# A change to a kernel

A Trainium2 kernel in Tile for eight cores. Each change is traced through the code before it is run; then its result is given, and at the end why.

## The reference

~~~python
import numpy as np
import jax
import jax.numpy as jnp
def _softmax(x, axis=-1):
    return jax.nn.softmax(x, axis=axis)
def _gelu(x):
    return jax.nn.gelu(x, approximate=True)
def _silu(x):
    return jax.nn.silu(x)
def _sigmoid(x):
    return jax.nn.sigmoid(x)
def _layernorm(x, axis=-1, eps=1e-05):
    m = jnp.mean(x, axis=axis, keepdims=True)
    v = jnp.var(x, axis=axis, keepdims=True)
    return (x - m) / jnp.sqrt(v + eps)
def _scatter_add(tgt, idx, src, axis=0):
    return tgt.at[idx].add(src)
def _segment_sum(src, seg, n):
    return jax.ops.segment_sum(src, seg, n)
kernel_name = 'mk_cond_seq_d1_seqx_r4_319652'
def setup_float32(seed: int=0):
    np.random.seed(seed)
    _w = jnp.asarray
    def _rec_inputs():
        import jax
        import jax.numpy as jnp
        _rk = jax.random.key(0)
        x = -0.0002928 + 1 * jax.random.normal(jax.random.fold_in(_rk, 1), (2, 1024, 256), jnp.float32)
        _lenS = 1024 - jax.random.randint(jax.random.fold_in(_rk, 7), (2,), 0, max(1, 1024 // 4) + 1, jnp.int32)
        _lenS2 = 1024 - jax.random.randint(jax.random.fold_in(_rk, 8), (2,), 0, max(1, 1024 // 4) + 1, jnp.int32)
        cond_1024 = 0.000887014 + 1.03683 * jax.random.normal(jax.random.fold_in(_rk, 11), (2, 256), jnp.float32)
        return (x, cond_1024)
    x, cond_1024 = _rec_inputs()
    def _L0_cond_setup():
        import math
        import jax, jax.numpy as jnp
        import numpy as np
        D_MODEL = 256
        N_HEADS = 16
        FFN_DIM = 1024
        EPS = 1e-05
        def _layernorm(x, w, b):
            mu = jnp.mean(x, axis=-1, keepdims=True)
            var = jnp.var(x, axis=-1, keepdims=True)
            return (x - mu) * jax.lax.rsqrt(var + EPS) * w + b
        def _modulate(x, shift, scale):
            return x * (1.0 + scale[:, None, :]) + shift[:, None, :]
        key = jax.random.key(0)
        ks = jax.random.split(key, 16)
        B, S, D, F = (2, 512, D_MODEL, FFN_DIM)
        s = 0.02
        return {'x': jax.random.normal(ks[0], (B, S, D), jnp.float32), 't_emb': jax.random.normal(ks[1], (B, D), jnp.float32), 'ln1_w': jnp.ones((D,), jnp.float32), 'ln1_b': jnp.zeros((D,), jnp.float32), 'ln2_w': jnp.ones((D,), jnp.float32), 'ln2_b': jnp.zeros((D,), jnp.float32), 'wq': jax.random.normal(ks[2], (D, D), jnp.float32) * s, 'bq': jnp.zeros((D,), jnp.float32), 'wk': jax.random.normal(ks[3], (D, D), jnp.float32) * s, 'bk': jnp.zeros((D,), jnp.float32), 'wv': jax.random.normal(ks[4], (D, D), jnp.float32) * s, 'bv': jnp.zeros((D,), jnp.float32), 'wo': jax.random.normal(ks[5], (D, D), jnp.float32) * s, 'bo': jnp.zeros((D,), jnp.float32), 'wt_attn': jax.random.normal(ks[6], (D, 2 * D), jnp.float32) * s, 'bt_attn': jnp.zeros((2 * D,), jnp.float32), 'wt_ffn': jax.random.normal(ks[7], (D, 2 * D), jnp.float32) * s, 'bt_ffn': jnp.zeros((2 * D,), jnp.float32), 'w1': jax.random.normal(ks[8], (D, F), jnp.float32) * s, 'b1': jnp.zeros((F,), jnp.float32), 'w2': jax.random.normal(ks[9], (F, D), jnp.float32) * s, 'b2': jnp.zeros((D,), jnp.float32)}
    _L0_cond_all = _L0_cond_setup()
    _L0_cond_in = {k: v for k, v in _L0_cond_all.items() if k in ('ln1_w', 'ln1_b', 'ln2_w', 'ln2_b', 'wq', 'bq', 'wk', 'bk', 'wv', 'bv', 'wo', 'bo', 'wt_attn', 'bt_attn', 'wt_ffn', 'bt_ffn', 'w1', 'b1', 'w2', 'b2')}
    del _L0_cond_all
    return {'x': x, 'cond_1024': cond_1024, 'L0_cond_ln1_w': _L0_cond_in['ln1_w'], 'L0_cond_ln1_b': _L0_cond_in['ln1_b'], 'L0_cond_ln2_w': _L0_cond_in['ln2_w'], 'L0_cond_ln2_b': _L0_cond_in['ln2_b'], 'L0_cond_wq': _L0_cond_in['wq'], 'L0_cond_bq': _L0_cond_in['bq'], 'L0_cond_wk': _L0_cond_in['wk'], 'L0_cond_bk': _L0_cond_in['bk'], 'L0_cond_wv': _L0_cond_in['wv'], 'L0_cond_bv': _L0_cond_in['bv'], 'L0_cond_wo': _L0_cond_in['wo'], 'L0_cond_bo': _L0_cond_in['bo'], 'L0_cond_wt_attn': _L0_cond_in['wt_attn'], 'L0_cond_bt_attn': _L0_cond_in['bt_attn'], 'L0_cond_wt_ffn': _L0_cond_in['wt_ffn'], 'L0_cond_bt_ffn': _L0_cond_in['bt_ffn'], 'L0_cond_w1': _L0_cond_in['w1'], 'L0_cond_b1': _L0_cond_in['b1'], 'L0_cond_w2': _L0_cond_in['w2'], 'L0_cond_b2': _L0_cond_in['b2']}
def reference_float32(x, cond_1024, L0_cond_ln1_w, L0_cond_ln1_b, L0_cond_ln2_w, L0_cond_ln2_b, L0_cond_wq, L0_cond_bq, L0_cond_wk, L0_cond_bk, L0_cond_wv, L0_cond_bv, L0_cond_wo, L0_cond_bo, L0_cond_wt_attn, L0_cond_bt_attn, L0_cond_wt_ffn, L0_cond_bt_ffn, L0_cond_w1, L0_cond_b1, L0_cond_w2, L0_cond_b2):
    import jax
    import jax.numpy as jnp
    def _L0_cond_ref(x, t_emb, ln1_w, ln1_b, ln2_w, ln2_b, wq, bq, wk, bk, wv, bv, wo, bo, wt_attn, bt_attn, wt_ffn, bt_ffn, w1, b1, w2, b2):
        import math
        import jax, jax.numpy as jnp
        import numpy as np
        D_MODEL = 256
        N_HEADS = 16
        FFN_DIM = 1024
        EPS = 1e-05
        def _layernorm(x, w, b):
            mu = jnp.mean(x, axis=-1, keepdims=True)
            var = jnp.var(x, axis=-1, keepdims=True)
            return (x - mu) * jax.lax.rsqrt(var + EPS) * w + b
        def _modulate(x, shift, scale):
            return x * (1.0 + scale[:, None, :]) + shift[:, None, :]
        B, S, D = x.shape
        H = N_HEADS
        hd = D // H
        residual = x
        xn = _layernorm(x, ln1_w, ln1_b)
        t_attn = t_emb @ wt_attn + bt_attn
        shift_a, scale_a = jnp.split(t_attn, 2, axis=-1)
        xn = _modulate(xn, shift_a, scale_a)
        q = (xn @ wq + bq).reshape(B, S, H, hd).transpose(0, 2, 1, 3)
        k = (xn @ wk + bk).reshape(B, S, H, hd).transpose(0, 2, 1, 3)
        v = (xn @ wv + bv).reshape(B, S, H, hd).transpose(0, 2, 1, 3)
        scores = jnp.einsum('bhqd,bhkd->bhqk', q, k) / math.sqrt(hd)
        attn = jax.nn.softmax(scores, axis=-1)
        out = jnp.einsum('bhqk,bhkd->bhqd', attn, v)
        out = out.transpose(0, 2, 1, 3).reshape(B, S, D)
        x = residual + (out @ wo + bo)
        residual = x
        xn = _layernorm(x, ln2_w, ln2_b)
        t_ffn = t_emb @ wt_ffn + bt_ffn
        shift_f, scale_f = jnp.split(t_ffn, 2, axis=-1)
        xn = _modulate(xn, shift_f, scale_f)
        h = jax.nn.gelu(xn @ w1 + b1, approximate=False)
        x = residual + (h @ w2 + b2)
        return x
    x = _L0_cond_ref(x, cond_1024, L0_cond_ln1_w, L0_cond_ln1_b, L0_cond_ln2_w, L0_cond_ln2_b, L0_cond_wq, L0_cond_bq, L0_cond_wk, L0_cond_bk, L0_cond_wv, L0_cond_bv, L0_cond_wo, L0_cond_bo, L0_cond_wt_attn, L0_cond_bt_attn, L0_cond_wt_ffn, L0_cond_bt_ffn, L0_cond_w1, L0_cond_b1, L0_cond_w2, L0_cond_b2)
    return x
_drawn_inputs = setup_float32
def setup_float32(seed=0):
    import zlib
    import numpy as np
    out = dict(_drawn_inputs(seed))
    spreads = {'L0_cond_ln1_w': (1.0, 0.6),
     'L0_cond_ln1_b': (0.0, 0.726),
     'L0_cond_ln2_w': (1.0, 0.6),
     'L0_cond_ln2_b': (0.0, 0.73),
     'L0_cond_bq': (0.0, 0.8),
     'L0_cond_bk': (0.0, 0.8),
     'L0_cond_bv': (0.0, 0.271),
     'L0_cond_bo': (0.0, 0.1),
     'L0_cond_bt_attn': (0.0, 0.748),
     'L0_cond_bt_ffn': (0.0, 0.482),
     'L0_cond_b1': (0.0, 0.1),
     'L0_cond_b2': (0.0, 0.1)}
    factors = {'L0_cond_wq': 8.0, 'L0_cond_wk': 8.0}
    for name, (base, spread) in spreads.items():
        noise = np.random.default_rng([zlib.crc32(name.encode()), seed]).standard_normal(out[name].shape)
        drawn = base * np.exp(spread * noise) if base else spread * noise
        out[name] = jnp.asarray(drawn.astype(out[name].dtype))
    for name, factor in factors.items():
        out[name] = (out[name] * factor).astype(out[name].dtype)
    return out
def setup_inputs():
    return {k: jnp.asarray(v).astype(jnp.bfloat16) for k, v in setup_float32(0).items()}
def reference(**inputs):
    out = reference_float32(**{k: v.astype(jnp.float32) for k, v in inputs.items()})
    return jax.tree.map(lambda v: v.astype(jnp.bfloat16), out)
~~~

## The kernel

This version passes the check below.

~~~python
from concourse import bass, mybir, masks
F32 = mybir.dt.float32
BF = mybir.dt.bfloat16
ALU = mybir.AluOpType
ACTF = mybir.ActivationFunctionType
AX = mybir.AxisListType
NG = 6
def input_shard_spec():
    return {
        "x": ("core_a", None, None),
        "cond_1024": ("core_a", None),
    }
def kernel(tc, ins, outs):
    nc = tc.nc
    L = {k[len("L0_cond_"):]: v for k, v in ins.items() if k.startswith("L0_cond_")}
    x, cond, out = ins["x"], ins["cond_1024"], outs[0]
    sp, act, pool, dve, pe = nc.sync, nc.scalar, nc.gpsimd, nc.vector, nc.tensor
    with (
        tc.sbuf_pool(name="const", bufs=1) as cp,
        tc.sbuf_pool(name="work", bufs=2) as wp,
        tc.sbuf_pool(name="pt", bufs=6) as ptp,
        tc.psum_pool(name="psS", bufs=3) as psS,
        tc.psum_pool(name="psT", bufs=3) as psT,
        tc.psum_pool(name="psO", bufs=1) as psO,
    ):
        def bank(p, name, dt=F32):
            return p.tile([128, 512 if dt == F32 else 1024], dt, name=name, tag="S" if p is psS else "T")
        xt = cp.tile([128, 4, 2, 256], BF, name="xt")
        for i in range(2):
            sp.dma_start(
                out=xt[:, 2 * i:2 * i + 2],
                in_=x[0, i * 512:(i + 1) * 512, :].rearrange("(b p t) d -> p b t d", b=2, t=2),
            )
        def cols(eng, ap, n, name):
            t = cp.tile([128, n], BF, name=name)
            eng.dma_start(out=t[:], in_=ap.rearrange("(c p) -> p c", p=128))
            return t
        def wload(eng, ap, kt, f, name):
            t = cp.tile([128, kt, f], BF, name=name)
            eng.dma_start(out=t[:], in_=ap.rearrange("(c p) f -> p c f", p=128))
            return t
        def bcast(eng, ap, name):
            t = cp.tile([128, 256], BF, name=name)
            eng.dma_start(out=t[:], in_=ap.rearrange("(o f) -> o f", o=1).broadcast_to([128, 256]))
            return t
        cT = cols(act, cond[0, :], 2, "cT")
        wta = wload(act, L["wt_attn"], 2, 512, "wta")
        wk = wload(sp, L["wk"], 2, 256, "wk")
        bta = cols(act, L["bt_attn"], 4, "bta")
        l1w = cols(act, L["ln1_w"], 2, "l1w")
        l1b = cols(sp, L["ln1_b"], 2, "l1b")
        wq = wload(sp, L["wq"], 2, 256, "wq")
        bqb = cp.tile([128, NG], BF, name="bqb")
        pool.memset(bqb[:], 0.0)
        for r in range(2):
            act.dma_start(out=bqb[64 * r:64 * r + 48, 0:5], in_=L["bq"][0:240].rearrange("(c p) -> p c", p=48))
            sp.dma_start(out=bqb[64 * r:64 * r + 16, 5:6], in_=L["bq"][240:256].rearrange("(c p) -> p c", p=16))
        wv = wload(sp, L["wv"], 2, 256, "wv")
        pid = sp.partition_id()
        qb = pid % 4
        xr = cp.tile([128, 2, 256], BF, name="xr")
        sp.dma_start(out=xr[:], in_=x[0, bass.ds(qb * 256, 256), :].rearrange("(p t) d -> p t d", t=2))
        wo = wload(sp, L["wo"], 2, 256, "wo")
        bvc = cols(sp, L["bv"], 2, "bvc")
        bo = bcast(sp, L["bo"], "bo")
        b2 = bcast(sp, L["b2"], "b2")
        wtf = wload(sp, L["wt_ffn"], 2, 512, "wtf")
        btf = cols(sp, L["bt_ffn"], 4, "btf")
        l2w = cols(sp, L["ln2_w"], 2, "l2w")
        l2b = cols(sp, L["ln2_b"], 2, "l2b")
        w1 = wload(sp, L["w1"], 2, 1024, "w1")
        b1r = cp.tile([128, 1024], BF, name="b1r")
        w2 = wload(sp, L["w2"], 8, 256, "w2")
        ident = cp.tile([128, 128], BF, name="ident")
        masks.make_identity(nc, ident[:])
        mhalf = cp.tile([128, 4], F32, name="mhalf")
        dve.memset(mhalf[:], -0.5)
        mask1 = cp.tile([128, 3], BF, name="mask1")
        dve.memset(mask1[:], 1.0)
        onecol = cp.tile([128, 1], F32, name="onecol")
        dve.memset(onecol[:], 1.0)
        for r in range(2):
            m = mask1[64 * r:64 * r + 64]
            pool.affine_select(out=m, in_=m, compare_op=ALU.is_ge, fill=0.0, base=0, pattern=[[-16, 3]],
                               channel_multiplier=1)
            pool.affine_select(out=m, in_=m, compare_op=ALU.is_ge, fill=0.0, base=15, pattern=[[16, 3]],
                               channel_multiplier=-1)
            o = onecol[64 * r:64 * r + 64]
            pool.affine_select(out=o, in_=o, compare_op=ALU.is_equal, fill=0.0, base=-48, pattern=[[0, 1]],
                               channel_multiplier=1)
        wkp = cp.tile([128, 2, NG, 64], BF, name="wkp")
        dve.memset(wkp[:], 0.0)
        act.copy(wkp[:, :, 0:5, 0:48], wk[:, :, 0:240].rearrange("p k (g c) -> p k g c", c=48))
        act.copy(wkp[:, :, 5, 0:16], wk[:, :, 240:256])
        wqp = cp.tile([128, 2, NG, 2, 64], BF, name="wqp")
        dve.memset(wqp[:], 0.0)
        for r in range(2):
            e = act.copy if r else pool.tensor_copy
            e(wqp[:, :, 0:5, r, 0:48], wq[:, :, 0:240].rearrange("p k (g c) -> p k g c", c=48))
            e(wqp[:, :, 5, r, 0:16], wq[:, :, 240:256])
        V = cp.tile([128, 8, 16, 17], BF, name="V")
        dve.memset(V[:, :, :, 16:17], 1.0)
        e0 = cp.tile([128, 128], BF, name="e0")
        dve.memset(e0[:], 0.0)
        dve.memset(e0[0:1, :], 1.0)
        dve.memset(b1r[:], 0.0)
        sp.dma_start(out=b1r[0:1, :], in_=L["b1"].rearrange("(o f) -> o f", o=1))
        bqf = cp.tile([128, NG], F32, name="bqf")
        pool.tensor_copy(bqf[:], bqb[:])
        KT = [cp.tile([128, 512], BF, name=f"KT{g}") for g in range(NG)]
        QM = [cp.tile([128, 256], BF, name=f"QM{h}") for h in range(16)]
        def condition(wt, bt, lw, lb, name):
            ps = bank(psT, "ps_c" + name)
            for c in range(4):
                for k in range(2):
                    pe.matmul(ps[:, c:c + 1], lhsT=wt[:, k, c * 128:(c + 1) * 128], rhs=cT[:, k:k + 1],
                              start=(k == 0), stop=(k == 1))
            t = cp.tile([128, 4], F32, name="t" + name)
            dve.tensor_tensor(t[:], ps[:, 0:4], bt[:], op=ALU.add)
            A = cp.tile([128, 2], F32, name="A" + name)
            C = cp.tile([128, 2], F32, name="C" + name)
            dve.scalar_tensor_tensor(A[:], in0=t[:, 2:4], scalar=1.0, in1=lw[:], op0=ALU.add, op1=ALU.mult)
            dve.scalar_tensor_tensor(C[:], in0=t[:, 2:4], scalar=1.0, in1=lb[:], op0=ALU.add, op1=ALU.mult)
            dve.tensor_tensor(C[:], C[:], t[:, 0:2], op=ALU.add)
            return A, C
        def stats(tiles, name):
            n = len(tiles)
            st = wp.tile([128, n, 6], F32, name="st" + name)
            mv = wp.tile([128, n, 2], F32, name="mv" + name)
            for t, s in enumerate(tiles):
                dve.bn_stats(st[:, t], s)
            for t in range(n):
                dve.bn_aggr(mv[:, t], st[:, t])
            ve = wp.tile([128, n], F32, name="ve" + name)
            rs = wp.tile([128, n], F32, name="rs" + name)
            dve.tensor_scalar(ve[:], mv[:, :, 1], 1e-5, None, op0=ALU.add)
            pool.tensor_tensor(rs[:], ve[:], mhalf[:, 0:n], op=ALU.pow)
            return mv, rs
        xnT = cp.tile([128, 2, 1024], BF, name="xnT")
        zt = cp.tile([128, 4, 2, 256], BF, name="zt")
        sts = []
        for i in range(2):
            tl = [xt[:, 2 * i + b, t] for b in range(2) for t in range(2)]
            sts.append((tl, stats(tl, f"x{i}")))
        A1, C1 = condition(wta, bta, l1w, l1b, "a")
        for i in range(2):
            tl, (mv, rs) = sts[i]
            nm = wp.tile([128, 4], F32, name=f"nm{i}")
            dve.scalar_tensor_tensor(nm[:], in0=mv[:, :, 0], scalar=-1.0, in1=rs[:], op0=ALU.mult, op1=ALU.mult)
            for j in range(4):
                b, t = j // 2, j % 2
                z = zt[:, 2 * i + b, t]
                if j < 3:
                    dve.tensor_scalar(z, tl[j], mv[:, j, 0:1], rs[:, j:j + 1], op0=ALU.subtract, op1=ALU.mult)
                else:
                    act.activation(z, tl[j], ACTF.Identity, scale=rs[:, j:j + 1], bias=nm[:, j:j + 1])
            for d in range(2):
                ps = bank(psS, "ps_t", BF)
                for j in range(4):
                    pe.transpose(ps[:, j * 128:(j + 1) * 128], zt[:, 2 * i + j // 2, j % 2, d * 128:(d + 1) * 128],
                                 ident[:])
                o = xnT[:, d, i * 512:(i + 1) * 512]
                if d == 0:
                    dve.tensor_scalar(o, ps[:, 0:512], A1[:, d:d + 1], C1[:, d:d + 1], op0=ALU.mult, op1=ALU.add)
                else:
                    act.activation(o, ps[:, 0:512], ACTF.Identity, scale=A1[:, d:d + 1], bias=C1[:, d:d + 1])
        pidp = pe.partition_id()
        qoff = (pidp % 4) * 256
        def emit_k(g):
            ps = bank(psT, "ps_k")
            for r in range(2):
                for k in range(2):
                    pe.matmul(ps[64 * r:64 * r + 64, :], lhsT=wkp[:, k, g, :], rhs=xnT[:, k, r * 512:(r + 1) * 512],
                              start=(k == 0), stop=(k == 1))
            act.activation(KT[g][:], ps[:], ACTF.Identity, bias=onecol[:])
        def emit_q(g, eng):
            ps = bank(psT, "ps_q")
            for k in range(2):
                pe.matmul(ps[:, 0:256], lhsT=wqp[:, k, g, :, :].rearrange("p r c -> p (r c)"),
                          rhs=xnT[:, k, bass.ds(qoff, 256)], start=(k == 0), stop=(k == 1))
            QT = wp.tile([128, 256], BF, name="QT", tag="QT")
            act.activation(QT[:], ps[:, 0:256], ACTF.Identity, bias=bqf[:, g:g + 1])
            for i in range(3 if g < 5 else 1):
                if eng is dve:
                    dve.tensor_scalar(QM[3 * g + i][:], QT[:], mask1f[:, i:i + 1], None, op0=ALU.mult)
                else:
                    pool.tensor_tensor(QM[3 * g + i][:], QT[:], mask1[:, i:i + 1].broadcast_to([128, 256]),
                                       op=ALU.mult)
        mask1f = cp.tile([128, 3], F32, name="mask1f")
        pool.tensor_copy(mask1f[:], mask1[:])
        def emit_v(k2, eng):
            ps = bank(psT, "ps_v")
            for kk in range(2):
                for k in range(2):
                    kt = 2 * k2 + kk
                    pe.matmul(ps[:, kk * 256:(kk + 1) * 256], lhsT=xnT[:, k, kt * 128:(kt + 1) * 128], rhs=wv[:, k, :],
                              start=(k == 0), stop=(k == 1))
            act.copy(V[:, 2 * k2:2 * k2 + 2, :, 0:16], ps[:].rearrange("p (t h d) -> p t h d", t=2, d=16))
        Mn = cp.tile([128, 32, 3], BF, name="Mn")
        def emit_max(u):
            qt, h = divmod(u, 16)
            g = h // 3
            for r in range(2):
                ps = bank(psS, "ps_s")
                pe.matmul(ps[:], lhsT=QM[h][64 * r:64 * r + 48, qt * 128:(qt + 1) * 128],
                          rhs=KT[g][64 * r:64 * r + 48, :], start=True, stop=True)
                dve.tensor_reduce(Mn[:, u, r:r + 1], ps[:], axis=AX.X, op=ALU.max, negate=True)
            pool.tensor_scalar(Mn[:, u, 2:3], Mn[:, u, 0:1], Mn[:, u, 1:2], None, op0=ALU.min)
            for r in range(2):
                sp.dma_start(out=QM[h][64 * r + 48:64 * r + 49, qt * 128:(qt + 1) * 128], in_=Mn[:, u, 2:3])
        def emit_soft(u, O):
            qt, h = divmod(u, 16)
            g = h // 3
            pts = []
            for r in range(2):
                ps = bank(psT, "ps_st")
                for kt in range(4):
                    pe.matmul(ps[:, kt * 128:(kt + 1) * 128], lhsT=KT[g][64 * r:64 * r + 49, kt * 128:(kt + 1) * 128],
                              rhs=QM[h][64 * r:64 * r + 49, qt * 128:(qt + 1) * 128], start=True, stop=True)
                PT = ptp.tile([128, 512], BF, name="PT")
                act.activation(PT[:], ps[:], ACTF.Exp, scale=0.25)
                pts.append(PT)
            for kt in range(8):
                for r in range(2):
                    pe.matmul(O[:, r, h * 17:(h + 1) * 17],
                              lhsT=pts[kt // 4][64 * r:64 * r + 64, (kt % 4) * 128:(kt % 4 + 1) * 128],
                              rhs=V[64 * r:64 * r + 64, kt, h, :], start=(kt == 0), stop=(kt == 7),
                              skip_group_check=True)
        st_ = {}
        def prep_tail():
            st_["A2"], st_["C2"] = condition(wtf, btf, l2w, l2b, "f")
            bvb = cp.tile([128, 2, 128], BF, name="bvb")
            pool.tensor_copy(bvb[:], bvc[:].unsqueeze(2).broadcast_to([128, 2, 128]))
            ps = bank(psS, "ps_b")
            for k in range(2):
                pe.matmul(ps[:, 0:256], lhsT=bvb[:, k, :], rhs=wo[:, k, :], start=(k == 0), stop=(k == 1))
            bw = cp.tile([128, 256], F32, name="bw")
            act.copy(bw[:], ps[:, 0:256])
            xb = cp.tile([128, 2, 256], F32, name="xb")
            pool.tensor_tensor(bw[:], bw[:], bo[:], op=ALU.add)
            pool.tensor_tensor(xb[:], xr[:], bw[:].unsqueeze(1).broadcast_to([128, 2, 256]), op=ALU.add)
            st_["xb"] = xb
        def emit_tail(qt, O):
            Ol = wp.tile([128, 272], F32, name="Ol")
            act.copy(Ol[:], O[:, 0, 0:272])
            Os = wp.tile([128, 16, 17], F32, name="Os")
            dve.tensor_tensor(Os[:].rearrange("p h d -> p (h d)"), O[:, 1, 0:272], Ol[:], op=ALU.add)
            rec = wp.tile([128, 16, 1], F32, name="rec")
            dve.reciprocal(rec[:], Os[:, :, 16:17])
            On = wp.tile([128, 256], BF, name="On")
            dve.tensor_tensor(On[:].rearrange("p (h d) -> p h d", d=16), Os[:, :, 0:16],
                              rec[:].broadcast_to([128, 16, 16]), op=ALU.mult)
            ps = bank(psS, "ps_ot", BF)
            for d in range(2):
                pe.transpose(ps[:, d * 128:(d + 1) * 128], On[:, d * 128:(d + 1) * 128], ident[:])
            OT = wp.tile([128, 2, 128], BF, name="OT")
            dve.tensor_copy(OT[:], ps[:, 0:256])
            ps = bank(psS, "ps_wo")
            for k in range(2):
                pe.matmul(ps[:, 0:256], lhsT=OT[:, k, :], rhs=wo[:, k, :], start=(k == 0), stop=(k == 1))
            x1 = wp.tile([128, 256], F32, name="x1")
            dve.tensor_tensor(x1[:], ps[:, 0:256], st_["xb"][:, qt], op=ALU.add)
            mv, rs = stats([x1[:]], "f")
            z2 = wp.tile([128, 256], BF, name="z2")
            dve.tensor_scalar(z2[:], x1[:], mv[:, 0, 0:1], rs[:, 0:1], op0=ALU.subtract, op1=ALU.mult)
            x1b = wp.tile([128, 256], F32, name="x1b")
            pool.tensor_tensor(x1b[:], x1[:], b2[:], op=ALU.add)
            ps = bank(psS, "ps_zt", BF)
            for d in range(2):
                pe.transpose(ps[:, d * 128:(d + 1) * 128], z2[:, d * 128:(d + 1) * 128], ident[:])
            xn2 = wp.tile([128, 2, 128], BF, name="xn2")
            A2, C2 = st_["A2"], st_["C2"]
            dve.tensor_scalar(xn2[:, 0], ps[:, 0:128], A2[:, 0:1], C2[:, 0:1], op0=ALU.mult, op1=ALU.add)
            dve.tensor_scalar(xn2[:, 1], ps[:, 128:256], A2[:, 1:2], C2[:, 1:2], op0=ALU.mult, op1=ALU.add)
            hT = wp.tile([128, 8, 128], BF, name="hT")
            for f4 in range(2):
                ps = bank(psT, "ps_h")
                for f in range(4):
                    o = ps[:, f * 128:(f + 1) * 128]
                    c = slice((4 * f4 + f) * 128, (4 * f4 + f + 1) * 128)
                    pe.matmul(o, lhsT=b1r[:, c], rhs=e0[:], start=True, stop=False)
                    for k in range(2):
                        pe.matmul(o, lhsT=w1[:, k, c], rhs=xn2[:, k, :], start=False, stop=(k == 1))
                act.activation(hT[:, 4 * f4:4 * f4 + 4, :], ps[:].rearrange("p (f t) -> p f t", f=4), ACTF.Gelu)
            ps = bank(psT, "ps_y")
            for f in range(8):
                pe.matmul(ps[:, 0:256], lhsT=hT[:, f, :], rhs=w2[:, f, :], start=(f == 0), stop=(f == 7))
            y = cp.tile([128, 256], BF, name=f"y{qt}")
            dve.tensor_tensor(y[:], ps[:, 0:256], x1b[:], op=ALU.add)
            every = cp.tile([128, 8, 256], BF, name=f"every{qt}")
            with tc.collective(replica_groups=[list(range(8))], shared_outs=[every[:]], sems=1) as cc:
                (recv,) = cc.sems
                inc = cc.remote_dma_broadcast_einops(every[:], y[:], remote_sem=recv, repeat="R p f -> S p R f")
                cc.wait_inc(recv, inc, acquire=[every[:]])
            (pool if qt == 0 else sp).dma_start(
                out=out.rearrange("b (q p t) d -> t p (b q) d", q=4, t=2)[qt], in_=every[:])
        emit_k(0)
        emit_q(0, dve)
        LA = 4
        O = {}
        for s in range(32 + LA):
            if s < 32:
                emit_max(s)
            if s < 15 and s % 3 == 0:
                g = s // 3 + 1
                emit_k(g)
                emit_q(g, pool)
            if s < 4:
                emit_v(s, act)
            if s == 10:
                prep_tail()
            u = s - LA
            if u >= 0:
                qt = u // 16
                if u % 16 == 0:
                    O[qt] = psO.tile([128, 2, 512], F32, name="O", tag="O")
                emit_soft(u, O[qt])
                if u % 16 == 15:
                    emit_tail(qt, O[qt])
~~~

## The check

Each version is built for the chip and then run in the instruction-level simulator with its race detector on. The run must end, and the outputs must be finite and agree with the reference within bounds. A version can fail by a data race, a semaphore race, a deadlock, NaN or inf, wrong values, a read of memory that it has not written, or a refusal by the build. The simulator fills memory that was never written with NaN and refuses most reads of bytes that still belong to an earlier tile. Tile gives a tile its slot at its first write; tiles of one tag take their slots in the order in which the code first writes them, while other ready work may be reordered; a deadlock over slots is found when the kernel is built. The race detector takes semaphore waits and drains, with what follows from them, as order. Queue order serves between TensorE's matmuls and transposes, except in the row-tile case below; on another engine it does not order a compute instruction's write after an earlier compute instruction's read, whatever the distance. It also counts as data races, when nothing orders them, two engines on one PSUM bank and 32-partition quadrant, reads included; two matmuls from different row tiles of one tiling mode into one bank and quadrant; and two Pool instructions in which different Q7 cores both read or both write the same 16 partitions, the cores being counted from each operand's start partition. A wait on an engine's compute instruction covers its earlier compute instructions. Most reads of SBUF or PSUM bytes last written under another tensor's name are refused, padding included.

## Change 1, to the kernel above

~~~diff
--- before.py
+++ after.py
@@ -25,6 +25,8 @@
     ):
         def bank(p, name, dt=F32):
             return p.tile([128, 512 if dt == F32 else 1024], dt, name=name, tag="S" if p is psS else "T")
+        pidp = pe.partition_id()
+        qoff = (pidp % 4) * 256
         xt = cp.tile([128, 4, 2, 256], BF, name="xt")
         for i in range(2):
             sp.dma_start(
@@ -44,17 +46,16 @@
             eng.dma_start(out=t[:], in_=ap.rearrange("(o f) -> o f", o=1).broadcast_to([128, 256]))
             return t
         cT = cols(act, cond[0, :], 2, "cT")
-        wta = wload(act, L["wt_attn"], 2, 512, "wta")
-        wk = wload(sp, L["wk"], 2, 256, "wk")
-        bta = cols(act, L["bt_attn"], 4, "bta")
-        l1w = cols(act, L["ln1_w"], 2, "l1w")
+        wk = wload(act, L["wk"], 2, 256, "wk")
+        wq = wload(act, L["wq"], 2, 256, "wq")
+        wta = wload(sp, L["wt_attn"], 2, 512, "wta")
+        bta = cols(sp, L["bt_attn"], 4, "bta")
+        l1w = cols(sp, L["ln1_w"], 2, "l1w")
         l1b = cols(sp, L["ln1_b"], 2, "l1b")
-        wq = wload(sp, L["wq"], 2, 256, "wq")
-        bqb = cp.tile([128, NG], BF, name="bqb")
-        pool.memset(bqb[:], 0.0)
-        for r in range(2):
-            act.dma_start(out=bqb[64 * r:64 * r + 48, 0:5], in_=L["bq"][0:240].rearrange("(c p) -> p c", p=48))
-            sp.dma_start(out=bqb[64 * r:64 * r + 16, 5:6], in_=L["bq"][240:256].rearrange("(c p) -> p c", p=16))
+        bqp = cp.tile([128, 3, 2, 64], BF, name="bqp")
+        dve.memset(bqp[:], 0.0)
+        sp.dma_start(out=bqp[0:1, 0:2, :, 0:48], in_=L["bq"][0:192].rearrange("(o t r p) -> o t r p", o=1, t=2, r=2))
+        sp.dma_start(out=bqp[0:1, 2, :, 0:32], in_=L["bq"][192:256].rearrange("(o r p) -> o r p", o=1, r=2))
         wv = wload(sp, L["wv"], 2, 256, "wv")
         pid = sp.partition_id()
         qb = pid % 4
@@ -71,16 +72,16 @@
         w1 = wload(sp, L["w1"], 2, 1024, "w1")
         b1r = cp.tile([128, 1024], BF, name="b1r")
         w2 = wload(sp, L["w2"], 8, 256, "w2")
+        mhalf = cp.tile([128, 4], F32, name="mhalf")
+        dve.memset(mhalf[:], -0.5)
+        mask1f = cp.tile([128, 3], F32, name="mask1f")
+        dve.memset(mask1f[:], 1.0)
+        onecol = cp.tile([128, 1], F32, name="onecol")
+        dve.memset(onecol[:], 1.0)
         ident = cp.tile([128, 128], BF, name="ident")
         masks.make_identity(nc, ident[:])
-        mhalf = cp.tile([128, 4], F32, name="mhalf")
-        dve.memset(mhalf[:], -0.5)
-        mask1 = cp.tile([128, 3], BF, name="mask1")
-        dve.memset(mask1[:], 1.0)
-        onecol = cp.tile([128, 1], F32, name="onecol")
-        dve.memset(onecol[:], 1.0)
         for r in range(2):
-            m = mask1[64 * r:64 * r + 64]
+            m = mask1f[64 * r:64 * r + 64]
             pool.affine_select(out=m, in_=m, compare_op=ALU.is_ge, fill=0.0, base=0, pattern=[[-16, 3]],
                                channel_multiplier=1)
             pool.affine_select(out=m, in_=m, compare_op=ALU.is_ge, fill=0.0, base=15, pattern=[[16, 3]],
@@ -88,27 +89,25 @@
             o = onecol[64 * r:64 * r + 64]
             pool.affine_select(out=o, in_=o, compare_op=ALU.is_equal, fill=0.0, base=-48, pattern=[[0, 1]],
                                channel_multiplier=1)
-        wkp = cp.tile([128, 2, NG, 64], BF, name="wkp")
+        mask1 = cp.tile([128, 3], BF, name="mask1")
+        pool.tensor_copy(mask1[:], mask1f[:])
+        wkp = cp.tile([128, 2, 3, 2, 64], BF, name="wkp")
         dve.memset(wkp[:], 0.0)
-        act.copy(wkp[:, :, 0:5, 0:48], wk[:, :, 0:240].rearrange("p k (g c) -> p k g c", c=48))
-        act.copy(wkp[:, :, 5, 0:16], wk[:, :, 240:256])
-        wqp = cp.tile([128, 2, NG, 2, 64], BF, name="wqp")
+        wqp = cp.tile([128, 2, 3, 2, 64], BF, name="wqp")
         dve.memset(wqp[:], 0.0)
-        for r in range(2):
-            e = act.copy if r else pool.tensor_copy
-            e(wqp[:, :, 0:5, r, 0:48], wq[:, :, 0:240].rearrange("p k (g c) -> p k g c", c=48))
-            e(wqp[:, :, 5, r, 0:16], wq[:, :, 240:256])
-        V = cp.tile([128, 8, 16, 17], BF, name="V")
-        dve.memset(V[:, :, :, 16:17], 1.0)
-        e0 = cp.tile([128, 128], BF, name="e0")
+        for wp_, w_ in ((wkp, wk), (wqp, wq)):
+            for k in range(2):
+                act.copy(wp_[:, k, 0:2, :, 0:48], w_[:, k, 0:192].rearrange("p (t r c) -> p t r c", t=2, r=2))
+                act.copy(wp_[:, k, 2, :, 0:32], w_[:, k, 192:256].rearrange("p (r c) -> p r c", r=2))
+        e0 = cp.tile([128, 256], BF, name="e0")
         dve.memset(e0[:], 0.0)
         dve.memset(e0[0:1, :], 1.0)
-        dve.memset(b1r[:], 0.0)
+        V = cp.tile([128, 8, 16, 17], BF, name="V")
+        pool.memset(V[:, :, :, 16:17], 1.0)
+        pool.memset(b1r[:], 0.0)
         sp.dma_start(out=b1r[0:1, :], in_=L["b1"].rearrange("(o f) -> o f", o=1))
-        bqf = cp.tile([128, NG], F32, name="bqf")
-        pool.tensor_copy(bqf[:], bqb[:])
-        KT = [cp.tile([128, 512], BF, name=f"KT{g}") for g in range(NG)]
-        QM = [cp.tile([128, 256], BF, name=f"QM{h}") for h in range(16)]
+        KT = [cp.tile([128, 1024], BF, name=f"KT{t}") for t in range(3)]
+        QM = [cp.tile([128, 256], BF, name=f"QM{p}") for p in range(8)]
         def condition(wt, bt, lw, lb, name):
             ps = bank(psT, "ps_c" + name)
             for c in range(4):
@@ -164,31 +163,38 @@
                     dve.tensor_scalar(o, ps[:, 0:512], A1[:, d:d + 1], C1[:, d:d + 1], op0=ALU.mult, op1=ALU.add)
                 else:
                     act.activation(o, ps[:, 0:512], ACTF.Identity, scale=A1[:, d:d + 1], bias=C1[:, d:d + 1])
-        pidp = pe.partition_id()
-        qoff = (pidp % 4) * 256
-        def emit_k(g):
-            ps = bank(psT, "ps_k")
-            for r in range(2):
+        PAIRS = [(t, i) for t in range(3) for i in range(3 if t < 2 else 2)]
+        def head_of(p, r):
+            t, i = PAIRS[p]
+            return 6 * t + (3 if t < 2 else 2) * r + i
+        def emit_k(t, engs):
+            for c in range(2):
+                ps = bank(psT, "ps_k")
                 for k in range(2):
-                    pe.matmul(ps[64 * r:64 * r + 64, :], lhsT=wkp[:, k, g, :], rhs=xnT[:, k, r * 512:(r + 1) * 512],
-                              start=(k == 0), stop=(k == 1))
-            act.activation(KT[g][:], ps[:], ACTF.Identity, bias=onecol[:])
-        def emit_q(g, eng):
+                    pe.matmul(ps[:], lhsT=wkp[:, k, t].rearrange("p r c -> p (r c)"),
+                              rhs=xnT[:, k, c * 512:(c + 1) * 512], start=(k == 0), stop=(k == 1))
+                o = KT[t][:, c * 512:(c + 1) * 512]
+                if engs[c] is act:
+                    act.activation(o, ps[:], ACTF.Identity, bias=onecol[:])
+                else:
+                    dve.tensor_scalar(o, ps[:], onecol[:], None, op0=ALU.add)
+        def emit_q(t, first):
             ps = bank(psT, "ps_q")
+            pe.matmul(ps[:, 0:256], lhsT=bqp[:, t].rearrange("p r c -> p (r c)"), rhs=e0[:], start=True, stop=False)
             for k in range(2):
-                pe.matmul(ps[:, 0:256], lhsT=wqp[:, k, g, :, :].rearrange("p r c -> p (r c)"),
-                          rhs=xnT[:, k, bass.ds(qoff, 256)], start=(k == 0), stop=(k == 1))
-            QT = wp.tile([128, 256], BF, name="QT", tag="QT")
-            act.activation(QT[:], ps[:, 0:256], ACTF.Identity, bias=bqf[:, g:g + 1])
-            for i in range(3 if g < 5 else 1):
-                if eng is dve:
-                    dve.tensor_scalar(QM[3 * g + i][:], QT[:], mask1f[:, i:i + 1], None, op0=ALU.mult)
-                else:
-                    pool.tensor_tensor(QM[3 * g + i][:], QT[:], mask1[:, i:i + 1].broadcast_to([128, 256]),
+                pe.matmul(ps[:, 0:256], lhsT=wqp[:, k, t].rearrange("p r c -> p (r c)"),
+                          rhs=xnT[:, k, bass.ds(qoff, 256)], start=False, stop=(k == 1))
+            n = 3 if t < 2 else 2
+            if first:
+                for i in range(n):
+                    dve.tensor_scalar(QM[i][:], ps[:, 0:256], mask1f[:, i:i + 1], None, op0=ALU.mult)
+            else:
+                QT = wp.tile([128, 256], BF, name="QT", tag="QT")
+                act.copy(QT[:], ps[:, 0:256])
+                for i in range(n):
+                    pool.tensor_tensor(QM[3 * t + i][:], QT[:], mask1[:, i:i + 1].broadcast_to([128, 256]),
                                        op=ALU.mult)
-        mask1f = cp.tile([128, 3], F32, name="mask1f")
-        pool.tensor_copy(mask1f[:], mask1[:])
-        def emit_v(k2, eng):
+        def emit_v(k2):
             ps = bank(psT, "ps_v")
             for kk in range(2):
                 for k in range(2):
@@ -196,36 +202,40 @@
                     pe.matmul(ps[:, kk * 256:(kk + 1) * 256], lhsT=xnT[:, k, kt * 128:(kt + 1) * 128], rhs=wv[:, k, :],
                               start=(k == 0), stop=(k == 1))
             act.copy(V[:, 2 * k2:2 * k2 + 2, :, 0:16], ps[:].rearrange("p (t h d) -> p t h d", t=2, d=16))
-        Mn = cp.tile([128, 32, 3], BF, name="Mn")
-        def emit_max(u):
-            qt, h = divmod(u, 16)
-            g = h // 3
-            for r in range(2):
-                ps = bank(psS, "ps_s")
-                pe.matmul(ps[:], lhsT=QM[h][64 * r:64 * r + 48, qt * 128:(qt + 1) * 128],
-                          rhs=KT[g][64 * r:64 * r + 48, :], start=True, stop=True)
-                dve.tensor_reduce(Mn[:, u, r:r + 1], ps[:], axis=AX.X, op=ALU.max, negate=True)
-            pool.tensor_scalar(Mn[:, u, 2:3], Mn[:, u, 0:1], Mn[:, u, 1:2], None, op0=ALU.min)
-            for r in range(2):
-                sp.dma_start(out=QM[h][64 * r + 48:64 * r + 49, qt * 128:(qt + 1) * 128], in_=Mn[:, u, 2:3])
-        def emit_soft(u, O):
-            qt, h = divmod(u, 16)
-            g = h // 3
-            pts = []
-            for r in range(2):
-                ps = bank(psT, "ps_st")
-                for kt in range(4):
-                    pe.matmul(ps[:, kt * 128:(kt + 1) * 128], lhsT=KT[g][64 * r:64 * r + 49, kt * 128:(kt + 1) * 128],
-                              rhs=QM[h][64 * r:64 * r + 49, qt * 128:(qt + 1) * 128], start=True, stop=True)
-                PT = ptp.tile([128, 512], BF, name="PT")
-                act.activation(PT[:], ps[:], ACTF.Exp, scale=0.25)
-                pts.append(PT)
-            for kt in range(8):
-                for r in range(2):
-                    pe.matmul(O[:, r, h * 17:(h + 1) * 17],
-                              lhsT=pts[kt // 4][64 * r:64 * r + 64, (kt % 4) * 128:(kt % 4 + 1) * 128],
-                              rhs=V[64 * r:64 * r + 64, kt, h, :], start=(kt == 0), stop=(kt == 7),
-                              skip_group_check=True)
+        Mn = cp.tile([128, 16, 2, 3], BF, name="Mn")
+        SQ = [(1, 0), (0, 0), (1, 1), (0, 1)]
+        TQ = [(0, 0), (1, 0), (0, 1), (1, 1)]
+        def s_mm(q):
+            P, (r, c) = q // 4, SQ[q % 4]
+            qt, p = divmod(P, 8)
+            rows = slice(64 * r, 64 * r + 64)
+            ps = bank(psS, "ps_s")
+            pe.matmul(ps[:], lhsT=QM[p][rows, qt * 128:(qt + 1) * 128],
+                      rhs=KT[PAIRS[p][0]][rows, c * 512:(c + 1) * 512], start=True, stop=True)
+            return ps
+        def s_red(q, ps):
+            P, (r, c) = q // 4, SQ[q % 4]
+            qt, p = divmod(P, 8)
+            dve.tensor_reduce(Mn[:, P, r, c:c + 1], ps[:], axis=AX.X, op=ALU.max, negate=True)
+            if c == 1:
+                pool.tensor_scalar(Mn[:, P, r, 2:3], Mn[:, P, r, 0:1], Mn[:, P, r, 1:2], None, op0=ALU.min)
+                sp.dma_start(out=QM[p][64 * r + 48:64 * r + 49, qt * 128:(qt + 1) * 128], in_=Mn[:, P, r, 2:3])
+        def t_mm(q, ps, ks):
+            P, (r, c) = q // 4, TQ[q % 4]
+            qt, p = divmod(P, 8)
+            rows = slice(64 * r, 64 * r + 64)
+            for kt in ks:
+                pe.matmul(ps[:, kt * 128:(kt + 1) * 128],
+                          lhsT=KT[PAIRS[p][0]][rows, c * 512 + kt * 128:c * 512 + (kt + 1) * 128],
+                          rhs=QM[p][rows, qt * 128:(qt + 1) * 128], start=True, stop=True)
+        def t_pv(q, PT, O):
+            P, (r, c) = q // 4, TQ[q % 4]
+            h = head_of(P % 8, r)
+            for kt in range(4):
+                for rr in range(2):
+                    pe.matmul(O[:, rr, h * 17:(h + 1) * 17], lhsT=PT[64 * rr:64 * rr + 64, kt * 128:(kt + 1) * 128],
+                              rhs=V[64 * rr:64 * rr + 64, 4 * c + kt, h, :], start=(q % 32 == 0 and kt == 0),
+                              stop=(q % 32 == 31 and kt == 3), skip_group_check=True)
         st_ = {}
         def prep_tail():
             st_["A2"], st_["C2"] = condition(wtf, btf, l2w, l2b, "f")
@@ -250,21 +260,26 @@
             On = wp.tile([128, 256], BF, name="On")
             dve.tensor_tensor(On[:].rearrange("p (h d) -> p h d", d=16), Os[:, :, 0:16],
                               rec[:].broadcast_to([128, 16, 16]), op=ALU.mult)
+            yield
             ps = bank(psS, "ps_ot", BF)
             for d in range(2):
                 pe.transpose(ps[:, d * 128:(d + 1) * 128], On[:, d * 128:(d + 1) * 128], ident[:])
             OT = wp.tile([128, 2, 128], BF, name="OT")
             dve.tensor_copy(OT[:], ps[:, 0:256])
+            yield
             ps = bank(psS, "ps_wo")
             for k in range(2):
                 pe.matmul(ps[:, 0:256], lhsT=OT[:, k, :], rhs=wo[:, k, :], start=(k == 0), stop=(k == 1))
             x1 = wp.tile([128, 256], F32, name="x1")
             dve.tensor_tensor(x1[:], ps[:, 0:256], st_["xb"][:, qt], op=ALU.add)
+            yield
             mv, rs = stats([x1[:]], "f")
+            yield
             z2 = wp.tile([128, 256], BF, name="z2")
             dve.tensor_scalar(z2[:], x1[:], mv[:, 0, 0:1], rs[:, 0:1], op0=ALU.subtract, op1=ALU.mult)
             x1b = wp.tile([128, 256], F32, name="x1b")
             pool.tensor_tensor(x1b[:], x1[:], b2[:], op=ALU.add)
+            yield
             ps = bank(psS, "ps_zt", BF)
             for d in range(2):
                 pe.transpose(ps[:, d * 128:(d + 1) * 128], z2[:, d * 128:(d + 1) * 128], ident[:])
@@ -274,19 +289,22 @@
             dve.tensor_scalar(xn2[:, 1], ps[:, 128:256], A2[:, 1:2], C2[:, 1:2], op0=ALU.mult, op1=ALU.add)
             hT = wp.tile([128, 8, 128], BF, name="hT")
             for f4 in range(2):
+                yield
                 ps = bank(psT, "ps_h")
                 for f in range(4):
                     o = ps[:, f * 128:(f + 1) * 128]
                     c = slice((4 * f4 + f) * 128, (4 * f4 + f + 1) * 128)
-                    pe.matmul(o, lhsT=b1r[:, c], rhs=e0[:], start=True, stop=False)
+                    pe.matmul(o, lhsT=b1r[:, c], rhs=e0[:, 0:128], start=True, stop=False)
                     for k in range(2):
                         pe.matmul(o, lhsT=w1[:, k, c], rhs=xn2[:, k, :], start=False, stop=(k == 1))
                 act.activation(hT[:, 4 * f4:4 * f4 + 4, :], ps[:].rearrange("p (f t) -> p f t", f=4), ACTF.Gelu)
+            yield
             ps = bank(psT, "ps_y")
             for f in range(8):
                 pe.matmul(ps[:, 0:256], lhsT=hT[:, f, :], rhs=w2[:, f, :], start=(f == 0), stop=(f == 7))
             y = cp.tile([128, 256], BF, name=f"y{qt}")
             dve.tensor_tensor(y[:], ps[:, 0:256], x1b[:], op=ALU.add)
+            yield
             every = cp.tile([128, 8, 256], BF, name=f"every{qt}")
             with tc.collective(replica_groups=[list(range(8))], shared_outs=[every[:]], sems=1) as cc:
                 (recv,) = cc.sems
@@ -294,26 +312,45 @@
                 cc.wait_inc(recv, inc, acquire=[every[:]])
             (pool if qt == 0 else sp).dma_start(
                 out=out.rearrange("b (q p t) d -> t p (b q) d", q=4, t=2)[qt], in_=every[:])
-        emit_k(0)
-        emit_q(0, dve)
-        LA = 4
-        O = {}
-        for s in range(32 + LA):
-            if s < 32:
-                emit_max(s)
-            if s < 15 and s % 3 == 0:
-                g = s // 3 + 1
-                emit_k(g)
-                emit_q(g, pool)
-            if s < 4:
-                emit_v(s, act)
-            if s == 10:
-                prep_tail()
-            u = s - LA
-            if u >= 0:
-                qt = u // 16
-                if u % 16 == 0:
-                    O[qt] = psO.tile([128, 2, 512], F32, name="O", tag="O")
-                emit_soft(u, O[qt])
-                if u % 16 == 15:
-                    emit_tail(qt, O[qt])
+        order = {mybir.EngineType.PE, mybir.EngineType.Activation, mybir.EngineType.DVE}
+        emit_k(0, (act, dve))
+        emit_q(0, True)
+        LAG, NQ = 10, 64
+        extra = {1: [lambda: emit_v(0), lambda: emit_v(1)], 3: [lambda: emit_k(1, (act, act))],
+                 5: [lambda: emit_v(2), lambda: emit_v(3)], 6: [lambda: emit_q(1, False)],
+                 14: [lambda: emit_k(2, (act, act))], 16: [lambda: emit_q(2, False)], 24: [prep_tail]}
+        O, PTs = {}, {}
+        tails = []
+        with tc.manual_schedule(engines=order):
+            for s in range(NQ + LAG + 2):
+                t = s - LAG
+                tp = None
+                if 0 <= t < NQ:
+                    tp = bank(psT, "ps_st")
+                    t_mm(t, tp, [0])
+                if s < NQ:
+                    sps = s_mm(s)
+                if tp is not None:
+                    t_mm(t, tp, [1, 2, 3])
+                    PTs[t] = ptp.tile([128, 512], BF, name="PT")
+                    act.activation(PTs[t][:], tp[:], ACTF.Exp, scale=0.25)
+                if s < NQ:
+                    s_red(s, sps)
+                v = t - 2
+                if 0 <= v < NQ:
+                    qt = v // 32
+                    if v % 32 == 0:
+                        O[qt] = psO.tile([128, 2, 512], F32, name="O", tag="O")
+                    t_pv(v, PTs.pop(v), O[qt])
+                    if v % 32 == 31:
+                        g = emit_tail(qt, O[qt])
+                        next(g)
+                        tails.append((s, g))
+                for f in extra.get(s, ()):
+                    f()
+                for (s0, g) in tails:
+                    if s > s0 and (s - s0) % 3 == 0:
+                        next(g, None)
+        for (_, g) in tails:
+            for _ in g:
+                pass
~~~

### Trace

1. The diff in order.
   - `pe.partition_id()` and `qoff` move to the top.
   - The `wk`, `wq`, `wta`, `bta` and `l1w` loads change queue. `bqb`/`bqf` become `bqp` [128,3,2,64], filled only in row 0.
   - `mask1f` becomes the F32 mask that `affine_select` edits, and `mask1` is its bf16 copy. `wkp` and `wqp` become [128,2,3,2,64].
   - `e0` widens to 256 columns. The `V` ones column and `b1r` are zeroed or set by Pool.
   - `KT` is 3 tiles of [128,1024] and `QM` is 8 tiles of [128,256].
   - `emit_k` and `emit_q` work per t. `emit_max`/`emit_soft` become `s_mm`, `s_red`, `t_mm` and `t_pv` over q = 0..63, with `Mn` [128,16,2,3].
   - `O` gets one `start` per bank. `emit_tail` becomes a generator with 9 yields. The driver runs 76 steps under `manual_schedule` for PE, Activation and DVE.

2. Removed names. `bqb`, `bqf`, `emit_max` and `emit_soft` have no remaining caller, and `emit_v(k2)` is called with one argument. `mask1f` now exists before `emit_q`. `qoff` is still read only by PE, through `bass.ds(qoff, 256)`. Nothing dangles.

3. Head layout. `w_[:, k, 0:192]` split as t=2, r=2, c=48 puts channel 96t+48r+c at slot (t,r,c), which is head 6t+3r+c//16. For t=2, channel 192+32r+c is head 12+2r+c//16. `head_of` returns 6t+3r+i, or 12+2r+i, in agreement. First pair: P=0 gives heads 0 and 3. Middle: P=4 is (1,1), heads 7 and 10. Last: P=7 is (2,1), heads 13 and 15. The bias slices 0:192 and 192:256 use the same split, with shapes [1,2,2,48] and [1,2,32] on both sides.

4. Are padding rows written? `wkp`, `wqp` and `bqp` are wholly memset before the partial copies and DMAs. In `emit_q` the bias matmul (`start=True`) contracts `bqp` with `e0`, whose row 0 is one and whose other rows are zero. Two accumulating matmuls follow, and projection rows 48..63 come out 0. `mask1f` keeps 16i ≤ p ≤ 15+16i with i ≤ 2, so QM rows 48..63 of each half are 0. KT row 48 is 0 plus `onecol` = 1, and rows 49..63 are 0. The wider 64-row contraction therefore adds only zeros before the max is installed.

5. Could the max row disturb a score still to be reduced? SQ is (1,0),(0,0),(1,1),(0,1). At q=2 both r=1 chunks have been issued, and `s_red` then writes row 112 of QM. At q=3 row 48 is written. Each DMA touches the half whose two `s_mm` calls come earlier, and Tile orders that DMA after the PE reads. For qt=1, columns 128:256 still have row 48 at 0, because the qt=0 DMAs touch only 0:128. For q=63, P=15, p=7, the same holds.

6. Does `t_mm` see the max? t=4P runs at step 4P+10, after the DMA for r=0 was traced at step 4P+3. The read of rows 0..63 overlaps row 48, so the dependency exists. Exp receives 0.25(s − max), with one max over both key chunks, as softmax requires.

7. Producers ahead of consumers. `emit_k(1)` at s=3 and `emit_q(1)` at s=6 precede P=3 at s=12. `emit_k(2)` at 14 and `emit_q(2)` at 16 precede P=6 at s=24. All `emit_v` calls end at s=5, before the first `t_pv` at s=12. `prep_tail` at 24 precedes the first tail at 43.

8. `O` accumulation. Is one start per bank enough for 16 heads? `start` holds at q=0 and q=32, kt=0, for rr=0 and rr=1, which lie in separate 2 KiB banks of `[128, 2, 512]`. The Trainium skill's PSUM page says `first_mm` clears the bits of the whole bank on the written quadrants, and that later groups on disjoint columns find clear bits and overwrite. M=128 covers all four quadrants, and heads own disjoint 17-column ranges. The second chunk c=1 of a head then finds set bits and adds. Bits of the first head survive, because no other start follows within the 32 quarters. PE is in the manual set, so the starting matmul stays first.

9. Row tiles and banks. `t_pv` sends row tile rr only to bank rr. `t_mm` for one t uses one r and one bank, and the `s_mm` between its pieces writes a psS bank. A slot reused by the other row tile first waits for the Exp or the reduction that read it, and that reader waited for the earlier matmul. psS 3 + psT 3 + psO 2 = 8 banks. `Ol` (ACT, bank 0) and `Os` (DVE, bank 1, after `Ol`) do not share a bank.

10. Does program order on three engines block on a slot? In each step `tp` is released by its Exp and `sps` by its `s_red` before another tile of that tag starts, extras included. PT lives from t to t+2: at most 3 of 6 buffers. Tail segments open and close every PSUM tile between yields. `O[0]` is read by `Ol` and `Os` in `next(g)` at s=43, before v=32 at s=44 writes `O[1]`. No release lies behind the write that needs it.

11. Generator count. Nine yields leave nine further calls: 46, 49, ..., 70 finish the first tail, its collective included. For qt=1, v=63 falls at s=75, the last step; the closing loop drains the rest. Both outputs are sent. Each core issues the broadcasts in the order qt=0, qt=1, and neither send waits for a later one.

12. Operands. Pool touches only SBUF in the changed lines: `QT` goes through `act.copy`, and the first `emit_q` masks from PSUM on DVE with an F32 scalar. Does the Pool copy `mask1` race with the half-tile `affine_select`, whose cores are counted from partition 64? The copy reads `mask1f` which the select wrote, so Tile waits on that write. The Pool memset of `V` column 16 is disjoint from the ACT writes 0:16, and `b1r` is memset before its DMA by a tracked overlap. KT bytes stay at 6 KiB, QM halves, and `e0` grows by 256 bytes.

13. Weighing. No fault follows from the printed lines. The riskiest new access is the shared-bank `O` accumulation; it is closed by `start=(q % 32 == 0 and kt == 0)` with PE held to program order. What remains uncertain is how the builder takes `manual_schedule` around a collective, which the printed lines do not show. The forecast is a pass.

Verdict before the run: it passes the check (chance of passing: 77 in 100).

### Result

The version passed the check.

## Why change 1 passed

A near version gave wrong values:

~~~text
AssertionError: relative error 1.194076e-01 > 2e-2
assert 0.11940759504764212 < 0.02
~~~

From that version to this one:

~~~diff
--- before.py
+++ after.py
@@ -235,6 +235,6 @@
                 for rr in range(2):
                     pe.matmul(O[:, rr, h * 17:(h + 1) * 17], lhsT=PT[64 * rr:64 * rr + 64, kt * 128:(kt + 1) * 128],
-                              rhs=V[64 * rr:64 * rr + 64, 4 * c + kt, h, :], start=(c == 0 and kt == 0),
-                              stop=(c == 1 and kt == 3), skip_group_check=True)
+                              rhs=V[64 * rr:64 * rr + 64, 4 * c + kt, h, :], start=(q % 32 == 0 and kt == 0),
+                              stop=(q % 32 == 31 and kt == 3), skip_group_check=True)
         st_ = {}
         def prep_tail():
~~~

The easiest place to break is the accumulation in `O`. Each bank `O[:, rr]` holds 16 heads of 17 columns, and `TQ = [(0, 0), (1, 0), (0, 1), (1, 1)]` leaves two heads open at once.

The deciding rule is from the Trainium skill's PSUM page. A starting matmul clears the written bits of its whole 2 KiB bank over the written quadrants. A later matmul without start overwrites where the bit is clear and adds where it is set.

The new line starts only at `q % 32 == 0 and kt == 0`, once per bank per `O` tile. Every other head finds clear bits on its own columns at c=0 and adds at c=1.

The near version used `start=(c == 0 and kt == 0)`. In each pair, the r=1 head's start cleared the r=0 head's bits between that head's two chunks. At c=1 the r=0 head then overwrote its c=0 sum: 512 of 1024 keys lost in 8 of 16 heads. Their part of the sum over `V`'s ones column was lost with them, so the quotient stayed finite: a softmax over half the keys. That fits `relative error 1.194076e-01 > 2e-2`, and only these flags differ.

The kernel before the change ran all eight kt of a head before the next head's `start=(kt == 0)`, so clearing finished heads' bits did no harm.

The trace in hindsight. The forecast was right. Step 8 decided it: one start per bank, disjoint 17-column ranges, and no second start within 32 quarters, which is the line on which the near version differs. Recounts agree: steps 3 to 7 on heads and issue order, eight banks in step 9, nine yields with calls at 46 to 70 in step 11, and the last `t_pv` at s=75. Step 13 left open how the builder takes `manual_schedule` around a collective; the pass settles that for the build and the simulator, while a chip was not run.

To carry over. When a change interleaves accumulation groups that share a PSUM bank and quadrants, list the start flags in issue order and check that none falls between two matmuls of a group still open there, even when the columns are disjoint.
